# A change to a kernel

A Trainium2 kernel in raw Bass. Each change is traced through the code before it is run; then its result is given, and at the end why.

## The inputs

From the reference program:

~~~python
kernel_name = 'mk_flamingo_gated_d2_seqx_r4_67ae4e'
~~~

The reference program's inputs, by name, type and shape:

~~~text
x: float32 [16, 128, 256]
ctx_1024: float32 [16, 128, 256]
mask_BxS_ik0: int32 [16, 128]
g_xattn: float32 [2]
g_ffn: float32 [2]
L0_xattn_Wq: float32 [256, 256]
L0_xattn_bq: float32 [256]
L0_xattn_Wk: float32 [256, 256]
L0_xattn_bk: float32 [256]
L0_xattn_Wv: float32 [256, 256]
L0_xattn_bv: float32 [256]
L0_xattn_Wo: float32 [256, 256]
L0_xattn_bo: float32 [256]
L0_ffn_Wg: float32 [16, 256]
L0_ffn_W1: float32 [16, 256, 256]
L0_ffn_W2: float32 [16, 128, 256]
L0_ffn_Ws1: float32 [256, 512]
L0_ffn_Ws2: float32 [256, 256]
L1_xattn_Wq: float32 [256, 256]
L1_xattn_bq: float32 [256]
L1_xattn_Wk: float32 [256, 256]
L1_xattn_bk: float32 [256]
L1_xattn_Wv: float32 [256, 256]
L1_xattn_bv: float32 [256]
L1_xattn_Wo: float32 [256, 256]
L1_xattn_bo: float32 [256]
L1_ffn_router_w: float32 [256, 8]
L1_ffn_router_b: float32 [8]
L1_ffn_W1: float32 [8, 256, 1024]
L1_ffn_b1: float32 [8, 1024]
L1_ffn_W2: float32 [8, 1024, 256]
L1_ffn_b2: float32 [8, 256]
~~~

## The kernel

This version passes the check below. Parts that the changes do not touch are left out, as marked.

~~~python
from contextlib import ExitStack
import concourse.bass as bass
from concourse import mybir
F32 = mybir.dt.float32
BF16 = mybir.dt.bfloat16
I32 = mybir.dt.int32
U16 = mybir.dt.uint16
ALU = mybir.AluOpType
ACT = mybir.ActivationFunctionType
AX = mybir.AxisListType
P = 128
T = 16
D = 256
KT = D // P
H = 16
HD = D // H
GH = 4
G = H // GH
VB = 3 * HD
# ... lines 20 to 23 left out
EPS = 1e-5
# ... lines 25 to 36 left out
class Tile:
    def __init__(self, r, off, unroll=2):
        self.r, self.off, self.unroll = r, off, unroll
    def plus(self, k):
        return Tile(self.r, self.off + k, self.unroll)
    @property
    def v(self):
        return self.unroll * self.r + self.off
    @property
    def par(self):
        return self.off % 2
    @property
    def half(self):
        return self.unroll // 2 * self.r + self.off // 2
    @property
    def quarter(self):
        assert self.unroll == 4
        return self.r + self.off // 4
def column_of(ap, n):
    return ap[:, n.v % T:n.v % T + 1]
def at(ap, i):
    return ap[:, bass.ds(i, 1), :].rearrange("p a d -> p (a d)")
def need(eng, sem, v):
    if isinstance(v, int) and v <= 0:
        return
    eng.wait_ge(sem, v)
# ... lines 63 to 84 left out
class Gate:
    def __init__(self, eng, passed):
        self.eng, self.passed, self.count, self.trips = eng, passed, 0, 1
    def __call__(self, *waits):
        for sem, v in waits:
            need(self.eng, sem, v)
# ... lines 91 to 106 left out
def inside(t, k):
    return not isinstance(t.v, int) or 0 <= t.v + k < T
# ... lines 109 to 138 left out
def build(nc, A, out):
    with ExitStack() as ctx:
        def sb(name, shape, dt=F32):
            return ctx.enter_context(nc.sbuf_tensor(name, shape, dt))
        def sem(name):
            return ctx.enter_context(nc.semaphore(name))
        def sem2(name):
            return [sem(f"{name}{i}") for i in range(2)]
        bank = [ctx.enter_context(nc.psum_tensor(f"bank{i}", [P, 512], F32)) for i in range(8)]
# ... lines 148 to 154 stand in the diff
        rb = sb("rb", [P, 8])
# ... lines 156 to 161 stand in the diff
        vareps = [sb(f"vareps{i}", [P, 1]) for i in range(2)]
        rstd = [sb(f"rstd{i}", [P, 1]) for i in range(2)]
        kept_rstd = sb("kept_rstd", [P, T])
        kept_shift = sb("kept_shift", [P, T])
        row = sb("row", [P, 2, T])
        slot = sb("slot", [P, 2, T], I32)
        best = sb("best", [P, 2, T])
        slot_pair = sb("slot_pair", [P, 2, 4], I32)
        taken = sb("taken", [P, 16])
        tail = sb("tail", [P, 16], I32)
        blank = sb("blank", [P, 2 * D + 2 * TAG], BF16)
        zeros = blank[:, 0:2 * D]
        choice = sb("choice", [P, 16 * 19 + 10])
        top = sb("top", [P, 2, 8])
        place = sb("place", [P, 2, 8], mybir.dt.uint32)
        gsel = sb("gsel", [P, 2, T])
        slot_now = sb("slot_now", [P, 2], I32)
        tile_row = sb("tile_row", [P, 48], I32)
        tile_expert = sb("tile_expert", [P, 48], I32)
        tile_code = sb("tile_code", [P, SLOT_TILES[1]])
        ident = cf[:, 0:128]
        parity = cf[:, 128:130]
        first_e = cf[:, 136:152]
        starts = cf[:, 160:208]
# ... lines 186 to 191 stand in the diff
        work = sb("work", [P, WORK])
        used = [0]
        def part(cols):
            v = work[:, used[0]:used[0] + cols]
            used[0] += cols
            return v
        xn = [part(D) for _ in range(4)]
        xnT = [part(KT * P) for _ in range(4)]
# ... lines 200 to 203 left out
        qT = [part(KT * P) for _ in range(2)]
        vpad = [part(H // 2 * VB) for _ in range(2)]
# ... lines 206 to 233 left out
        rows_in = [v.bitcast(I32).rearrange("p (i d) -> p i d", i=2) for v in rows_tagged]
# ... lines 235 to 247 left out
        whom = whom.bitcast(I32)
# ... lines 249 to 264 left out
        qmask = arena[:, o:o + 2 * T * P].bitcast(I32)
        bias32 = arena[:, o + 2 * T * P:o + 2 * T * P + 8 * D].bitcast(F32)
        o = 7 * 2 * SLAB[1] + SLAB[1]
        qrow = arena[:, o:o + T * P].rearrange("p (t q) -> p t q", t=T)
# ... lines 269 to 280 left out
        xg = [nc.dram_tensor(f"xg{L}", [EXPERTS[L] * REGION + SPARE[L] * P, w], dt, kind="Internal").ap()
              for L, (w, dt) in enumerate(((2 * D, BF16), (D + TAG, I32)))]
        y = nc.dram_tensor("y0", [SLOT_TILES[0] * P, D], F32, kind="Internal").ap()
        const_in = sem("const_in")
        cf_in, cb_in, stairs_in, gate_in, mask_in = sem("cf_in"), sem("cb_in"), sem("stairs_in"), sem("gate_in"), sem("mask_in")
        wat_in = {n: sem("wat_in_" + n) for n in "qkvo"}
        bv_in = sem("bv_in")
        ctx_in, x_in = sem2("ctx_in"), sem2("x_in")
        stage_in = sem2("stage_in")
        sw_in = sem("sw_in")
        zero_set, zero_out = sem("zero_set"), sem("zero_out")
        set_ok, half_set = sem("set_ok"), sem("half_set")
        ones_ok = sem("ones_ok")
        st_ok, mv_ok, ve_ok, rstd_ok, xn_ok, pe_T, xnT_ok = (
            sem2(s) for s in ("st_ok", "mv_ok", "ve_ok", "rstd_ok", "xn_ok", "pe_T", "xnT_ok"))
        pe_k, pe_v, pe_q = sem("pe_k"), sem("pe_v"), sem("pe_q")
        k_ok, v_ok, q_ok = sem("k_ok"), sem("v_ok"), sem("q_ok")
        bias_ok, row_ok, qrow_ok = sem("bias_ok"), sem("row_ok"), sem("qrow_ok")
        pe_s, mx_ok, mh_ok, ml_ok, pe_mt, mt_ok = (sem(s) for s in ("pe_s", "mx_ok", "mh_ok", "ml_ok", "pe_mt", "mt_ok"))
        pe_e, exp_ok, pe_pv = sem("pe_e"), sem("exp_ok"), sem("pe_pv")
        ln_ok, rs_ok, o_ok, pe_o, x_ok = (sem(s) for s in ("ln_ok", "rs_ok", "o_ok", "pe_o", "x_ok"))
        hi_ok, lo_ok = sem2("hi_ok"), sem2("lo_ok")
        ahead_in, ahead_hi, ahead_lo = sem("ahead_in"), sem("ahead_hi"), sem("ahead_lo")
        pe_lg, lg_ok, kept_ok, xr_ok, xshi_ok, xs_ok = (
            sem(s) for s in ("pe_lg", "lg_ok", "kept_ok", "xr_ok", "xshi_ok", "xs_ok"))
        dve_link = sem("dve_link")
        picked, both_ok, pe_rank, rank_read, pair_ok = (
            sem(s) for s in ("picked", "both_ok", "pe_rank", "rank_read", "pair_ok"))
        expo_ok, m_ok, slot_ok, tail_ok = (sem(s) for s in ("expo_ok", "m_ok", "slot_ok", "tail_ok"))
        tail_out = sem2("tail_out")
        xthi_ok, xt_ok, index_ok = sem("xthi_ok"), sem("xt_ok"), sem("index_ok")
        scattered = sem2("scattered")
        sh_up, sh_sig, sh_h, sh_hi, sh_lo, sh_dn, sh_x = (
            sem("sh_" + s) for s in ("up", "sig", "h", "hi", "lo", "dn", "x"))
        sws_ok = sem("sws_ok")
        ex = [{s: sem(f"ex{L}_{s}") for s in
               ("rows0", "rows1", "pe_rT", "rT", "up", "upb", "sig", "h", "ha", "hi", "lo", "dn", "y") + (() if L else ("out0", "out1"))}
              for L in range(2)]
        got = sem("got")
        blank_ok, code_ok, less_ok, fade_ok, tag_ok = (sem(s) for s in ("blank_ok", "code_ok", "less_ok", "fade_ok", "tag_ok"))
        tags_read, same_ok, inverse_ok, weight_ok, scaled = (
            sem(s) for s in ("tags_read", "same_ok", "inverse_ok", "weight_ok", "scaled"))
        added = [sem(f"added{i}") for i in range(4)]
        half_ok, cx_ok = sem("half_ok"), sem("cx_ok")
        now_ok = sem("now_ok")
        b2_in = sem("b2_in")
        stored = sem2("stored")
        gate_sem = {e: sem("gate_" + e) for e in ("act", "dve", "pe", "pool", "sp")}
        def fill_tails(eng, L, first, n, done):
            regs = [eng.alloc_register(f"tail{L}_{first}_{i}") for i in range(4)]
            for e in range(first, first + n, 4):
                eng.reg_load(regs, tail[0:1, e:e + 4])
                for r in regs:
                    after = nc.s_assert_within(eng.snap(r), 0, EXPERTS[L] * REGION - P,
                                               skip_runtime_bounds_check_because="a region has P rows more than tokens")
                    eng.dma_start(xg[L][bass.ds(after, P), :], blank[:].bitcast(I32) if L else zeros).then_inc(done, 16)
        block = ctx.enter_context(nc.Block())
        @block.sync
        def _(sp):
            small = [(wr[:].rearrange("p k e -> p (k e)"), A["wr"]), (b1[:], A["b1"]),
                     (rb[:], A["L1_ffn_router_b"].partition_broadcast(P))]
            assert len(small) == SMALL
            def load_x(t):
                sp.dma_start(at(x, t.v), A["x"][bass.ds(t.v, 1)].rearrange("a p d -> (a p) d")).then_inc(x_in[t.par], 16)
            def load_ctx(L, t):
                n = t.plus(T * L)
                need(sp, pe_v, n.v - 1)
                sp.dma_start(ctxT[t.par], A["ctxT"][bass.ds(t.v, 1)].rearrange("a p d -> (a p) d")).then_inc(ctx_in[t.par], 16)
            def load_stage(L, step):
                for tile, half, n in staged(L, step):
# ... lines 351 to 354 left out
                    sp.dma_start(stage[:, c], A[f"slab{L}"][tile][:, c]).then_inc(stage_in[half], 16)
            def load_ahead_stage(step):
                tile, half, k = AHEAD[step]
                need(sp, ahead_lo, k)
                sp.dma_start(stage[:, slab_half(1, 1)], A["slab1"][tile][:, slab_half(1, half)]).then_inc(ahead_in, 16)
            def load_wat(L, n):
                i = "qkvo".index(n)
                sp.dma_start(wat[:, i].rearrange("p k d -> p (k d)"), A[f"wat{L}"][i]).then_inc(wat_in[n], 16)
            def store(t):
                need(sp, x_ok, t.v + T + 1)
                sp.dma_start(out[bass.ds(t.v * P, P), :], at(x, t.v)).then_inc(stored[t.par], 16)
            def load_bias(L):
                need(sp, bias_ok, 2 * L)
                sp.dma_start(bias32, A[f"bias{L}"].partition_broadcast(P)).then_inc(bv_in, 16)
            load_x(Tile(0, 0))
            sp.dma_start(cf[:], A["cf"]).then_inc(cf_in, 16)
# ... lines 371 to 373 left out
            sp.dma_start(cb[:].bitcast(U16), A["cb"]).then_inc(cb_in, 16)
            sp.dma_start(stairs.bitcast(U16), A["stairs"]).then_inc(stairs_in, 16)
            load_wat(0, "q")
            sp.dma_start(gates[:], A["gates"].partition_broadcast(P)).then_inc(gate_in, 16)
# ... lines 378 to 384 left out
            for L in range(2):
# ... lines 386 to 391 left out
                def attend(t, L=L):
# ... lines 393 to 401 left out
                    if L == 0 and t.v == 3:
                        sp.dma_start(sstage, A["shared_w"]).then_inc(sw_in, 16)
# ... lines 404 to 408 left out
                    sp.dma_start(xg[L][bass.ds(some * t.v + EXPERTS[L] * REGION, some), :],
                                 blank[some * t.par:some * t.par + some, :].bitcast(I32) if L else zeros[0:some, :]).then_inc(zero_out, 16)
# ... lines 411 to 442 left out
                        sp.dma_start((rows_in if L else rows0)[J.par][:, i, :], xg[L][bass.ds(row_of(J, i), P), :]).then_inc(s[f"rows{J.par}"], 16)
                def load_ahead(J, L=L, load_rows=load_rows):
                    if not isinstance(J.v, int) or J.v + 2 < SLOT_TILES[L] // 2:
                        load_rows(J.plus(2))
                load_rows(Tile(0, 0))
                load_rows(Tile(0, 1))
                if L == 0:
# ... lines 450 to 455 stand in the diff
                tiles(sp, SLOT_TILES[L] // 2, 2, 2, load_ahead)
            for s in stored:
                sp.wait_ge(s, 16 * T // 2)
        @block.gpsimd
        def _(pool):
            gate = Gate(pool, gate_sem["pool"])
            pool.memset(zeros[:], 0.0).then_inc(zero_set, 1)
            pool.memset(mhalf[:], -0.5).then_inc(half_set, 1)
            pool.wait_ge(half_set, 1)
            pool.memset(blank[:, 2 * D:2 * D + 2 * TAG], 0.0).then_inc(half_set, 1)
# ... lines 466 to 471 stand in the diff
                for tile, half, n in staged(L, step):
                    c = slab_half(L, half)
                    pool.wait_ge(hi_ok[half], n + 1)
                    if L and tile == 7:
                        pool.wait_ge(q_ok, T + T // 2 * (half + 1))
                    pool.tensor_tensor(wlo[L][:, tile, c], stage[:, c], whi[L][:, tile, c], ALU.subtract).then_inc(lo_ok[half], 1)
            def split_ahead(step):
                tile, half, k = AHEAD[step]
                c = slab_half(1, half)
# ... lines 481 to 486 left out
            def fetch(t):
# ... lines 488 to 490 left out
                pool.tensor_copy(slot_now[:].unsqueeze(2), slot[:, :, bass.ds(t.v, 1)]).then_inc(now_ok, 1)
# ... lines 492 to 499 left out
            def low_turned(t):
                need(pool, xnT_ok[1], t.v + 1)
                gate((xthi_ok, t.v + 1))
                pool.tensor_tensor(at(xT, t.v)[:, KT * P:], xnT[2 + t.par], at(xT, t.v)[:, 0:KT * P], ALU.subtract).then_inc(xt_ok, 1)
# ... lines 504 to 506 left out
            def scatter(L, t):
# ... lines 508 to 511 left out
                for c in range(2):
                    pool.indirect_dma_start(xg[L], bass.IndirectOffsetOnAxis(ap=slot_pair[:, c, t.v % 4:t.v % 4 + 1], axis=0),
                                            xs_tagged[t.par].bitcast(I32) if L else xs[t.par][:, 0:2 * D], None).then_inc(scattered[t.par], 16)
# ... lines 515 to 520 left out
            def add_rows(j):
# ... lines 522 to 524 left out
                pool.indirect_dma_start(out, bass.IndirectOffsetOnAxis(ap=whom[:, j:j + 1], axis=0), yrow[j % 4 // 2][:, j % 2, :], None,
                                        compute_op=ALU.add).then_inc(added[j % 4], 16)
            for L in range(2):
                if L:
                    pool.wait_ge(cf_in, 16)
                    pool.tensor_copy(blank[:, 2 * D:2 * D + 2].bitcast(F32), ids[:, T:T + 1]).then_inc(blank_ok, 1)
                    for o in range(2):
                        pool.wait_ge(ex[0][f"out{o}"], 16 * SLOT_TILES[0] // 4)
# ... lines 533 to 539 stand in the diff
                power(0, Tile(0, T * L + 1))
                if L:
                    fetch(Tile(0, 2))
                def attend(t, L=L):
                    made, sent = rows_at(t), rows_sent(t)
                    jobs = staged(L, t.v - 1) if 1 <= t.v < T else []
                    if inside(t, -1) and t.v < T:
                        if jobs or L == 0:
# ... lines 548 to 602 left out
        def _(act):
            gate = Gate(act, gate_sem["act"])
            def keys(L, t):
                n = t.plus(T * L)
                need(act, pe_k, n.v + 1)
                need(act, pe_e, 4 * n.v - 4)
                for a in range(2):
                    i = act.activation(kbd[t.par][:, :, a, :], bank[6][:, 0:D].rearrange("p (m t) -> p m t", m=KT), ACT.Copy,
                                       scale=parity[:, a:a + 1])
                i.then_inc(k_ok, 1)
            def values(L, t):
                n = t.plus(T * L)
                need(act, pe_v, n.v + 1)
                if inside(t, 1):
                    need(act, pe_k, n.v + 2)
# ... lines 618 to 626 stand in the diff
                need(act, pe_T[w], n.v + 1)
                need(act, pe_lg if w else pe_q, n.v - 1)
                if w == 0 and inside(t, -4):
                    need(act, pe_T[1], n.v - 3)
                if w and L == 0:
                    need(act, xt_ok, t.v - 1)
                    gate((pe_T[1], t.v + 1))
                    act.activation(at(xT, t.v)[:, 0:KT * P], bank[5][:, D:2 * D], ACT.Copy).then_inc(xthi_ok, 1)
                act.activation(xnT[2 * w + t.par], bank[5][:, w * D:(w + 1) * D], ACT.Copy).then_inc(xnT_ok[w], 1)
            def high_rows(L, t):
                n = t.plus(T * L)
                gate((kept_ok, n.v + 1), (xs_ok, n.v), (scattered[t.par], 32 * n.half))
                act.activation(xr, at(x, t.v), ACT.Identity, scale=kept_rstd[:, bass.ds(t.v, 1)],
# ... lines 640 to 645 left out
            def max_copy(L, t):
                n = t.plus(T * L)
                need(act, pe_mt, n.v + 1)
                need(act, pe_e, 4 * n.v)
# ... lines 650 to 657 left out
            def exps(L, t):
                n = t.plus(T * L)
                for i in range(4):
                    need(act, pe_e, 4 * n.v + i + 1)
# ... lines 662 to 674 left out
                need(act, sh_dn, t.v - 1)
                act.activation(sh_hhi[t.par], sh_hid[t.par], ACT.Copy).then_inc(sh_hi, 1)
            def shared(pair):
                for q in pair:
                    shared_gate(q)
                for q in pair:
                    shared_high(q)
            def split_hi(L, tile, half, n):
# ... lines 683 to 689 stand in the diff
                tile, half, k = AHEAD[step]
                act.wait_ge(ahead_in, 16 * (k + 1))
                act.activation(whi[1][:, tile, slab_half(1, half)], stage[:, slab_half(1, 1)], ACT.Copy).then_inc(ahead_hi, 1)
            act.wait_ge(gate_in, 16)
            act.activation(tgate[:], gates[:], ACT.Tanh).then_inc(set_ok, 1)
            act.wait_ge(cf_in, 16)
            for L in range(2):
                act.add_instruction(mybir.InstLoadActFuncSet(name=nc.get_next_instruction_name(), act_func_set_id=LN_EXP, ins=[], outs=[]))
                if L == 0:
                    xnT_copy(0, L, Tile(0, 0))
# ... lines 700 to 707 stand in the diff
                def attend(t, L=L):
                    rows = rows_at(t)
                    if inside(t, 1):
                        xnT_copy(0, L, t.plus(1))
                    if inside(t, -3) and t.v < T + 1:
                        xnT_copy(1, L, t.plus(-3))
                    if t.v == T + 1:
                        xnT_copy(1, L, t.plus(-2))
# ... lines 716 to 723 left out
                    if L and t.v >= 7 and (t.v % 2 or t.v >= T):
                        fade({T: 10, T + 1: 12, T + 2: 14}.get(t.v, t.v - 7))
                    last = 0 if t.v < T else len(rows) if L else 1
                    for k in rows[:last]:
                        high_rows(L, k)
                    if L == 0 and t.v >= T:
                        shared(pair_of(2 * (t.v - T) + 2))
                        for k in rows[1:2]:
# ... lines 732 to 739 stand in the diff
                            high_rows(L, k)
                        exps(L, t)
                        for i, job in enumerate(staged(L, t.v)):
                            split_hi(L, *job)
                            if t.v == T - 1 and i == 0:
                                inverse_sums(L, t)
                        if L == 0 and t.v in AHEAD:
                            split_ahead(t.v)
# ... lines 748 to 805 left out
        def _(dve):
            gate = Gate(dve, gate_sem["dve"])
            links = [0]
            def link(i):
                links[0] += 1
                i.then_inc(dve_link, 1)
                dve.wait_ge(dve_link, links[0])
            def moments(w, L, t, *waits):
                n = t.plus(T * L)
                gate(*waits)
                dve.bn_stats(stats[w][:], at(x, t.v)).then_inc(st_ok[w], 1)
                gate((st_ok[w], n.v + 1))
                dve.bn_aggr(meanvar[w][:], stats[w][:]).then_inc(mv_ok[w], 1)
                need(dve, mv_ok[w], n.v + 1)
                dve.tensor_scalar(vareps[w][:], meanvar[w][:, 1:2], EPS, None, ALU.add).then_inc(ve_ok[w], 1)
            def normalise(w, L, t):
                n = t.plus(T * L)
                need(dve, rstd_ok[w], n.v + 1)
                need(dve, pe_T[w], n.v - 1)
                over = column_of(kept_rstd, t) if w else rstd[w][:]
                dve.tensor_scalar(xn[2 * w + t.par], at(x, t.v), meanvar[w][:, 0:1], over, ALU.subtract,
                                  ALU.mult).then_inc(xn_ok[w], 1)
                if w:
                    dve.tensor_scalar(column_of(kept_shift, t), meanvar[w][:, 0:1], over, -1.0, ALU.mult,
                                      ALU.mult).then_inc(kept_ok, 1)
            def scores(L, t):
# ... lines 832 to 834 left out
                    if i == 1:
                        need(dve, mx_ok, 4 * n.v + 1)
                    dve.tensor_reduce(rowmax[:, i, :], bank[i][:].rearrange("p (c t) -> p c t", c=GH), AX.X, ALU.max).then_inc(mx_ok, 1)
                to = mrow.rearrange("p (i c) -> p i c", i=4)
                need(dve, mx_ok, 4 * n.v + 4)
                need(dve, pe_mt, n.v)
                dve.tensor_scalar(to[:, :, 0:GH], rowmax, -1.0, None, ALU.mult).then_inc(mh_ok, 1)
# ... lines 842 to 853 stand in the diff
                need(dve, pe_o, n.v)
                link(dve.scalar_tensor_tensor(out=oT, in0=bank[4][:, D:2 * D], scalar=-1.0, in1=rsum, op0=ALU.mult, op1=ALU.mult))
                link(dve.scalar_tensor_tensor(out=rsum, in0=bank[4][:, 0:D], scalar=tgate[:, L:L + 1], in1=rsum, op0=ALU.mult,
                                              op1=ALU.mult))
                dve.scalar_tensor_tensor(out=oT, in0=oT, scalar=2.0, in1=rsum, op0=ALU.add, op1=ALU.mult).then_inc(o_ok, 1)
            def residual(L, t):
                n = t.plus(T * L)
                need(dve, pe_o, n.v + 1)
                dve.tensor_tensor(at(x, t.v), bank[7][:, 0:D], at(x, t.v), ALU.add).then_inc(x_ok, 1)
            def bias_high(L, half):
                c = slice(2 * D * half, 2 * D * (half + 1))
                if half:
                    dve.wait_ge(set_ok, 1)
                    link(dve.tensor_scalar(bias32[:, 3 * D:4 * D], bias32[:, 3 * D:4 * D], tgate[:, L:L + 1], None, ALU.mult))
                else:
                    dve.wait_ge(bv_in, 16 * (L + 1))
                link(dve.tensor_copy(bias3[:, c], bias32[:, c]))
                dve.tensor_tensor(bias32[:, c], bias32[:, c], bias3[:, c], ALU.subtract).then_inc(dve_link, 1)
                links[0] += 1
            def bias_low(L, half):
                c = slice(2 * D * half, 2 * D * (half + 1))
                dve.wait_ge(dve_link, links[0])
                dve.tensor_copy(bias3[32:64, c], bias32[32:64, c])
                link(dve.tensor_copy(bias3[64:128, c], bias32[64:128, c]))
                link(dve.tensor_tensor(bias32[64:128, c], bias32[64:128, c], bias3[64:128, c], ALU.subtract))
                dve.tensor_copy(bias3[64:128, c], bias32[64:128, c]).then_inc(bias_ok, 1)
            def combine(t):
                need(dve, got, 32 * (t.v + 1))
                for c, done in enumerate((half_ok, cx_ok)):
                    dve.scalar_tensor_tensor(out=at(x, t.v), in0=gathered[t.par][c], scalar=gsel[:, c, bass.ds(t.v, 1)],
                                             in1=at(x, t.v), op0=ALU.mult, op1=ALU.add).then_inc(done, 1)
                    if c == 0:
                        need(dve, half_ok, t.v + 1)
            def logits(L, t):
# ... lines 888 to 890 left out
                if L == 0:
                    dve.tensor_scalar(pair, bank[7][:, D:D + E], 0.0, None, ALU.add)
                    dve.tensor_scalar(at(logit.rearrange("p (t e) -> p t e", t=T), t.v), bank[7][:, D:D + E], 0.0, None,
                                      ALU.add).then_inc(lg_ok, 1)
                else:
                    dve.tensor_tensor(pair, bank[7][:, D:D + E], rb[:], ALU.add).then_inc(lg_ok, 1)
            def choose(L, t, part):
# ... lines 898 to 900 left out
                if part < 2:
# ... lines 902 to 905 left out
                    if part:
                        link(dve.tensor_copy(m, place[:, :, 0:2].rearrange("p t c -> p c t")))
                        link(dve.tensor_tensor(oh, first_e[:, 0:E].unsqueeze(1).unsqueeze(1).to_broadcast([P, 2, 2, E]),
                                               m.unsqueeze(3).to_broadcast([P, 2, 2, E]), ALU.is_equal))
                        dve.tensor_tensor(both.rearrange("p (t e) -> p t e", t=2), oh[:, 0], oh[:, 1], ALU.add).then_inc(both_ok, 1)
                        if L:
                            dve.tensor_scalar(tags[:, t.v:t.v + 2, 1], m[:, 0, :], -1.0, float(E), ALU.mult, ALU.add)
                            need(dve, fade_ok, t.half)
                            dve.tensor_tensor(less, top[:, :, 1], top[:, :, 0], ALU.subtract).then_inc(less_ok, 1)
                        else:
                            dve.tensor_scalar(best[:, :, t.v:t.v + 2], top[:, :, 0:2].rearrange("p t c -> p c t"), 1.0, None, ALU.mult)
                elif part == 2:
                    need(dve, pe_rank, n.half + 1)
                    link(dve.tensor_tensor(rank, bank[7][:, D + 32:D + 32 + 2 * E].rearrange("p (t e) -> p t e", t=2),
                                           taken[:, 0:E].unsqueeze(1).to_broadcast([P, 2, E]), ALU.add))
                    dve.tensor_tensor(taken[:, 0:E], taken[:, 0:E], bank[7][:, D + 96:D + 96 + E], ALU.add).then_inc(rank_read, 1)
                else:
                    link(dve.tensor_tensor(prod, oh, rank.unsqueeze(1).to_broadcast([P, 2, 2, E]), ALU.mult))
                    link(dve.tensor_reduce(m3, prod, AX.X, ALU.add))
# ... lines 925 to 927 left out
                    if L == 0:
                        dve.tensor_scalar(row[:, :, t.v:t.v + 2], m3, 1.0, None, ALU.mult).then_inc(row_ok, 1)
            def shared_h(t):
                need(dve, sh_sig, t.v + 1)
                need(dve, sh_lo, t.v - 1)
                dve.tensor_tensor(sh_hid[t.par], bank[t.par][:, 0:2 * P], sh_act[t.par], ALU.mult).then_inc(sh_h, 1)
# ... lines 934 to 936 left out
            def shared_x(t):
                need(dve, sh_dn, t.v + 1)
                need(dve, xr_ok, t.v + 1)
                dve.scalar_tensor_tensor(out=at(x, t.v), in0=bank[2 + t.par][:, 0:D], scalar=tgate[:, 2:3],
                                         in1=at(x, t.v), op0=ALU.mult, op1=ALU.add).then_inc(sh_x, 1)
# ... lines 942 to 950 left out
            for L in range(2):
# ... lines 952 to 957 left out
                t0, t1 = Tile(0, 0), Tile(0, 1)
                if L == 0:
                    pads()
                    moments(0, L, t0, loaded(t0))
                    bias_high(L, 0)
                    normalise(0, L, t0)
                    bias_low(L, 0)
                    moments(0, L, t1, loaded(t1))
                    bias_high(L, 1)
                    normalise(0, L, t1)
                    bias_low(L, 1)
                    dve.wait_ge(cf_in, 16)
                    link(dve.tensor_copy(taken[:, 0:EXPERTS[L]], region[:, 0:EXPERTS[L]]))
                else:
# ... lines 972 to 979 stand in the diff
                    pads()
                    dve.memset(tags.rearrange("p t k -> p (t k)"), 0.0).then_inc(dve_link, 1)
                    links[0] += 1
                    dve.wait_ge(dve_link, links[0])
                    dve.tensor_copy(tags[:, :, 0], ids[:, 0:T])
                    combine(t0)
                    moments(0, L, t0, loaded(t0))
                    normalise(0, L, t0)
                    combine(t1)
# ... lines 989 to 1005 stand in the diff
                        combine(t.plus(2))
                    if inside(t, 2):
                        moments(0, L, t.plus(2), loaded(t.plus(2)))
                    if inside(t, -2) and t.v < T:
                        moments(1, L, t.plus(-2), (x_ok, t.v + T * L - 1))
                    if inside(t, 2):
                        normalise(0, L, t.plus(2))
# ... lines 1013 to 1058 left out
                count, whole = small[8][:, 0:E], small[9].bitcast(I32)[:, 0:E]
                link(dve.tensor_tensor(count, taken[:, 0:E], region[:, 0:E], ALU.subtract))
                link(dve.tensor_scalar(whole, count, float(P - 1), None, ALU.add))
# ... lines 1062 to 1064 left out
                link(dve.tensor_scalar(count, ends[0], -1.0, float(REGION), ALU.mult, ALU.add))
                step, a = 1, 0
                while step < E:
                    dve.tensor_copy(ends[1 - a][:, 0:step], ends[a][:, 0:step])
                    link(dve.tensor_tensor(ends[1 - a][:, step:E], ends[a][:, step:E], ends[a][:, 0:E - step], ALU.add))
# ... lines 1070 to 1073 left out
                link(dve.tensor_tensor(over, starts[:, 0:nj].unsqueeze(2).to_broadcast([P, nj, E]),
                                       ends[a].unsqueeze(1).to_broadcast([P, nj, E]), ALU.is_ge))
                link(dve.tensor_tensor(skip, over, count.unsqueeze(1).to_broadcast([P, nj, E]), ALU.mult))
                te_f, row_f = rtmp[0][:, 512:512 + nj], rtmp[0][:, 576:576 + nj]
                dve.tensor_reduce(te_f, over, AX.X, ALU.add)
                link(dve.tensor_reduce(row_f, skip, AX.X, ALU.add))
                dve.tensor_scalar(tile_expert[:, 0:nj], te_f, float(E - 1), None, ALU.min)
                link(dve.tensor_tensor(row_f, row_f, starts[:, 0:nj], ALU.add))
# ... lines 1082 to 1089 left out
                if L:
                    dve.tensor_scalar(tile_code[:], te_f, -1.0, float(E), ALU.mult, ALU.add).then_inc(code_ok, 1)
                def weights_begin(L=L, E=E, small=small):
                    dve.tensor_tensor(small[1], best[:, 1, :], best[:, 0, :], ALU.subtract).then_inc(m_ok, 1)
                    if L == 0:
                        dve.tensor_tensor(rtmp[0][:, 0:T * E].rearrange("p (t e) -> p t e", t=T),
                                          logit.rearrange("p (t e) -> p t e", t=T),
                                          best[:, 0, :].unsqueeze(2).to_broadcast([P, T, E]), ALU.subtract).then_inc(m_ok, 1)
                def weights_end(L=L, E=E, small=small):
                    if L == 0:
                        dve.wait_ge(expo_ok, 2)
                        link(dve.tensor_reduce(small[3], rtmp[1][:, 0:T * E].rearrange("p (t e) -> p t e", t=T), AX.X, ALU.add))
                    else:
                        dve.wait_ge(expo_ok, 3)
                        link(dve.tensor_scalar(small[3], small[2], 1.0, None, ALU.add))
                    link(dve.reciprocal(small[3], small[3]))
                    link(dve.tensor_scalar(gsel[:, 0, :], small[3], tgate[:, 2 + L:3 + L], None, ALU.mult))
                    dve.tensor_tensor(gsel[:, 1, :], gsel[:, 0, :], small[2], ALU.mult)
                def slots_begin(E=E, count=count, over=before_row(2), skip=before_row(3)):
                    rows_f = row[:].rearrange("p c t -> p (c t)")
                    link(dve.tensor_tensor(over, rows_f.unsqueeze(2).to_broadcast([P, 2 * T, E - 1]),
                                           region[:, 1:E].unsqueeze(1).to_broadcast([P, 2 * T, E - 1]), ALU.is_ge))
                    link(dve.tensor_tensor(skip, over, count[:, 0:E - 1].unsqueeze(1).to_broadcast([P, 2 * T, E - 1]), ALU.mult))
                def slots_end(L=L, skip=before_row(3)):
                    link(dve.tensor_reduce(rtmp[0][:, 640:640 + 2 * T], skip, AX.X, ALU.add))
# ... lines 1115 to 1128 left out
                def result(j, L=L, s=s, number=number):
                    need(dve, s["dn"], j.v + 1)
                    J = j.off % 4 // 2
                    if L == 0:
                        need(dve, s[f"out{J}"], 16 * j.quarter)
                    to = yrow[J][:, j.par, :]
                    if L and isinstance(j.v, int) and j.v == 0:
                        dve.wait_ge(b2_in, 16)
                    if L == 0:
                        dve.tensor_copy(to, bank[6 + j.par][:, 0:D]).then_inc(s["y"], 1)
                    else:
                        dve.tensor_tensor(yraw[j.par], bank[6 + j.par][:, 0:D], column(b2.rearrange("p e d -> p (e d)"), 0, number[j.off][1], 7 * D, D), ALU.add).then_inc(s["y"], 1)
# ... lines 1141 to 1143 left out
                        dve.tensor_scalar(to, yraw[j.par], weight[:, bass.ds(j.v, 1)], tgate[:, 3:4], ALU.mult, ALU.mult).then_inc(scaled, 1)
                def weigh(j, s=s):
# ... lines 1146 to 1151 left out
                    dve.tensor_scalar(inv, fade, 1.0, None, ALU.add).then_inc(inverse_ok, 1)
# ... lines 1153 to 1158 left out
                    dve.tensor_tensor(weight[:, c], weight[:, c], inv, ALU.mult).then_inc(weight_ok, 1)
                def expert0(j, s=s, result=result):
# ... lines 1161 to 1165 left out
                    dve.tensor_tensor(hid0[q], bank[2 + q][:, 0:P], sig0[q], ALU.mult).then_inc(s["h"], 1)
# ... lines 1167 to 1171 left out
                def expert1(j, s=s, result=result, experts=experts, number=number):
# ... lines 1173 to 1183 left out
                    for m in range(4):
                        i = dve.tensor_scalar(hid[j.par][:, m * P:(m + 1) * P], bank[2 + 2 * j.par][:, m * P:(m + 1) * P],
                                              column(b1, m, e, 7 * F1 // P, 1), 0.0, ALU.add, ALU.max)
# ... lines 1187 to 1207 left out
        def _(pe):
# ... lines 1209 to 1214 left out
            def proj_k(L, t):
                n = t.plus(T * L)
                need(pe, ctx_in[t.par], 16 * (n.half + 1))
                need(pe, q_ok, n.v)
                for m in range(KT):
                    to = bank[6][:, m * P:(m + 1) * P]
                    for k in range(KT):
                        pe.matmul(to, wat[:, 1, k, m * P:(m + 1) * P], ctxT[t.par][:, k * P:(k + 1) * P], start=(k == 0), stop=False)
                    i = pe.matmul(to, bias3[:, D + m * P:D + (m + 1) * P], terms, start=False, stop=True)
                i.then_inc(pe_k, 1)
            def proj_v(L, t):
                n = t.plus(T * L)
                need(pe, ctx_in[t.par], 16 * (n.half + 1))
                need(pe, q_ok, n.v + 1)
                to = bank[6][:, D:2 * D]
                for k in range(KT):
                    pe.matmul(to, ctxT[t.par][:, k * P:(k + 1) * P], wat[:, 2, k, :], start=(k == 0), stop=False)
                pe.matmul(to, terms, bias3[:, 2 * D:3 * D], start=False, stop=True).then_inc(pe_v, 1)
            def proj_q(L, t):
                n = t.plus(T * L)
                need(pe, xnT_ok[0], n.v + 1)
                need(pe, k_ok, n.v + 1)
                need(pe, v_ok, n.v)
                for m in range(KT):
# ... lines 1239 to 1245 stand in the diff
            def hide(turned, last):
                for b in range(4):
                    for i in range(4):
                        first = turned * STAIR + 96 - 32 * b
                        mm = pe.matmul(bank[i][:].rearrange("p (c t) -> p c t", c=GH)[:, :, strip(b)], stairs[strip(i), first:first + P],
                                       identb[strip(i), strip(i)].unsqueeze(1).to_broadcast([32, GH, 32]), start=False,
                                       stop=(last and b == 3), skip_group_check=True)
                        if last and b == 3:
                            mm.then_inc(pe_s, 1)
            def score(L, t):
                n = t.plus(T * L)
                need(pe, q_ok, n.v + 1)
                need(pe, k_ok, n.v + 1)
                need(pe, exp_ok, 4 * n.v)
                for m in range(KT):
                    for i in range(4):
                        mm = pe.matmul(bank[i][:, m * D:(m + 1) * D], qT[t.par][strip(i), m * P:(m + 1) * P],
# ... lines 1263 to 1276 left out
            def score_turned(L, t):
                n = t.plus(T * L)
                need(pe, ml_ok, n.v + 1)
                for c in range(GH):
                    for i in range(4):
                        pe.matmul(bank[i][:, c * P:(c + 1) * P], kbd[t.par][strip(i), c // 2, c % 2, :],
                                  qT[t.par][strip(i), c // 2 * P:(c // 2 + 1) * P], start=(c == 0), stop=False, skip_group_check=True)
                if L == 0:
                    hide(1, False)
            def less_max(L, t):
                n = t.plus(T * L)
                need(pe, mt_ok, n.v + 1)
                for c in range(GH):
                    for i in range(4):
                        mm = pe.matmul(bank[i][:, c * P:(c + 1) * P], pick[strip(i), c * P:(c + 1) * P], mT[strip(i), :], start=False,
                                       stop=(c == GH - 1), skip_group_check=True)
                        if c == GH - 1:
                            mm.then_inc(pe_e, 1)
            def weigh_v(L, t):
# ... lines 1296 to 1299 left out
                for c in range(GH):
                    m, a = c // 2, c % 2
                    for part_ in range(2):
                        out_cols = slice(part_ * D + m * P, part_ * D + (m + 1) * P)
                        for i in range(4):
                            w = vpad[t.par][:, (m * GH + i) * VB:(m * GH + i + 1) * VB] if part_ == 0 else onesv
                            mm = pe.matmul(bank[4][strip(i), out_cols], w[:, a * HD:a * HD + 32], probT[i][:, c * P:(c + 1) * P],
# ... lines 1307 to 1312 left out
            def proj_o(L, t):
# ... lines 1314 to 1317 left out
                pe.matmul(bank[7][:, 0:D], terms, bias3[:, 3 * D:4 * D], start=False, stop=True).then_inc(pe_o, 1)
# ... lines 1319 to 1350 left out
            def shared_up(t):
# ... lines 1352 to 1356 left out
                xt = at(xT, t.v)
# ... lines 1358 to 1370 left out
            for L in range(2):
                t0, t1 = Tile(0, 0), Tile(0, 1)
                idle(12)
                if L == 0:
                    pe.wait_ge(cf_in, 16)
                    turn_x(0, L, t0)
                    pe.wait_ge(cb_in, 16)
                pe.wait_ge(wat_in["k"], 16 * (L + 1))
                pe.wait_ge(bias_ok, 2 * L + 1)
                proj_k(L, t0)
                if L:
                    idle(12)
# ... lines 1383 to 1388 stand in the diff
                proj_v(L, t0)
                proj_k(L, t1)
                need(pe, xnT_ok[0], T * L + 1)
                turn_x(0, L, t1)
                pe.wait_ge(wat_in["o"], 16 * (L + 1))
                if L == 0:
                    pe.wait_ge(const_in, 16 * SMALL)
# ... lines 1396 to 1471 left out
                def turn_rows(j, s=s, rows=rows1 if L else rows0):
                    J = j.off % 4 // 2
                    need(pe, s[f"rows{J}"], 32 * (j.quarter + 1))
                    need(pe, s["rT"], j.v - 1)
                    to = bank[j.par][:, 0:2 * P].bitcast(BF16)
                    for c in range(4):
                        i = pe.transpose(to[:, c * P:(c + 1) * P], rows[J][:, j.par, c * P:(c + 1) * P], identb)
# ... lines 1479 to 1483 left out
                def up(e, j, L, m, k, to):
                    c = m * P + k * (2 * SLAB[1] if L else 2 * F0)
                    hi, lo = (rowsT[j.off % 4][:, i * P:(i + 1) * P] for i in (k, KT + k))
                    for q, (w, v) in enumerate(((w_hi, hi), (w_hi, lo), (w_lo, hi))):
                        i = pe.matmul(to, column(w, c, e, most, P), v, start=(k == 0 and q == 0),
# ... lines 1489 to 1587 left out
def laid_out(inputs):
    import numpy as np
    v = {k: np.asarray(a) for k, a in inputs.items()}
    c = np.ascontiguousarray
# ... lines 1592 to 1594 left out
    f["gates"] = c(np.concatenate([v["g_xattn"], v["g_ffn"]]))
    for L in range(2):
        f[f"bias{L}"] = c(np.concatenate([v[f"L{L}_xattn_b{n}"] for n in "qkvo"]))
    def down(w):
        return w.reshape(KT, P, -1).transpose(1, 0, 2)
    f["ctxT"] = c(v["ctx_1024"].reshape(T, P, KT, P).transpose(0, 3, 2, 1).reshape(T, P, KT * P))
    for L in range(2):
        w = [v[f"L{L}_xattn_W{n}"] for n in "qkvo"]
        if L:
            w = [a.T for a in w]
# ... lines 1605 to 1610 stand in the diff
    f["slab1"] = c(np.concatenate([v["L1_ffn_W1"].reshape(16, P, F1),
                                   v["L1_ffn_W2"].reshape(16, 4, P, D).transpose(0, 2, 1, 3).reshape(16, P, 4 * D)], 2))
    f["shared_w"] = c(np.concatenate([down(v["L0_ffn_Ws1"]).reshape(P, -1), down(v["L0_ffn_Ws2"]).reshape(P, -1)], 1))
    p, q = np.arange(P)[:, None], np.arange(P)[None, :]
# ... lines 1615 to 1621 stand in the diff
                                np.broadcast_to((p % 32 == 0) & (p < 96), (P, P))], 1).astype(np.float32).view(np.uint16)[:, 1::2])
    j, u = p % 32, np.arange(STAIR)[None, :] - 96
    f["stairs"] = c(np.concatenate([np.where(u < j, NEG, 0.0), np.where(u > j, NEG, 0.0)], 1).astype(np.float32).view(np.uint16)[:, 1::2])
    return f
def kernel(**inputs):
    import concourse.bacc as bacc
    from concourse.bass_utils import run_bass_kernel_spmd
    nc = bacc.Bacc("TRN2", target_bir_lowering=False, num_devices=1)
# ... lines 1630 to 1636 left out
    return r.results[0]["out_x"][:T * P].reshape(T, P, D)
~~~

## The check

Each version is built for the chip and then run in the instruction-level simulator with its race detector on. The run must end, and the outputs must be finite and agree with the reference within bounds. A version can fail by a data race, a semaphore race, a deadlock, NaN or inf, wrong values, a read of memory that it has not written, or a refusal by the build. The simulator fills memory that was never written with NaN and refuses most reads of bytes that still belong to an earlier tile.

## Change 1, to the kernel above

~~~diff
--- before.py
+++ after.py
@@ -148,7 +148,7 @@
         x = sb("x", [P, T, D])
         arena = sb("arena", [P, 65536], BF16)
         wat = sb("wat", [P, 4, KT, D])
-        cf = sb("cf", [P, 224 + VB + T + 1])
+        cf = sb("cf", [P, 224 + VB + T + 2])
         cb = sb("cb", [P, CB * P], BF16)
         bias3 = sb("bias3", [P, 4 * D], BF16)
         wr = sb("wr", [P, KT, 24])
@@ -156,6 +156,9 @@
         gates = sb("gates", [P, 4])
         tgate = sb("tgate", [P, 4])
         mhalf = sb("mhalf", [P, 1])
+        asked = sb("asked", [P, T], I32)
+        shown = sb("shown", [P, T])
+        bare = sb("bare", [P, 1])
         b1 = sb("b1", [P, 8 * F1 // P])
         stats = [sb(f"stats{i}", [P, 6]) for i in range(2)]
         meanvar = [sb(f"meanvar{i}", [P, 2]) for i in range(2)]
@@ -186,6 +189,7 @@
         region = cf[:, 208:224]
         onesv = cf[:, 224:224 + VB]
         ids = cf[:, 224 + VB:224 + VB + T + 1]
+        selected = cf[:, 224 + VB + T + 1:224 + VB + T + 2]
         identb, onesb, earlier = (cb[:, i * P:(i + 1) * P] for i in range(3))
         pick = cb[:, 3 * P:7 * P]
         terms = cb[:, 7 * P:8 * P]
@@ -296,6 +300,7 @@
         pe_k, pe_v, pe_q = sem("pe_k"), sem("pe_v"), sem("pe_q")
         k_ok, v_ok, q_ok = sem("k_ok"), sem("v_ok"), sem("q_ok")
         bias_ok, row_ok, qrow_ok = sem("bias_ok"), sem("row_ok"), sem("qrow_ok")
+        bare_ok = sem("bare_ok")
         pe_s, mx_ok, mh_ok, ml_ok, pe_mt, mt_ok = (sem(s) for s in ("pe_s", "mx_ok", "mh_ok", "ml_ok", "pe_mt", "mt_ok"))
         pe_e, exp_ok, pe_pv = sem("pe_e"), sem("exp_ok"), sem("pe_pv")
         ln_ok, rs_ok, o_ok, pe_o, x_ok = (sem(s) for s in ("ln_ok", "rs_ok", "o_ok", "pe_o", "x_ok"))
@@ -450,6 +455,7 @@
                     sp.wait_ge(sh_up, T)
                     load_bias(1)
                     sp.dma_start(qmask, A["qmask"].partition_broadcast(P)).then_inc(mask_in, 16)
+                    sp.dma_start(asked[:], A["qmask_rows"]).then_inc(mask_in, 16)
                 if L:
                     sp.wait_ge(code_ok, 1)
                     sp.dma_start(b2, A["L1_ffn_b2"].rearrange("e d -> (e d)").partition_broadcast(P).rearrange("p (e d) -> p e d", e=8)).then_inc(b2_in, 16)
@@ -466,6 +472,11 @@
             pool.wait_ge(half_set, 2)
             def power(w, n):
                 need(pool, ve_ok[w], n.v + 1)
+                if w == 0 and n.v >= T:
+                    pool.tensor_tensor(bare[:], vareps[w][:], mhalf[:], ALU.pow).then_inc(bare_ok, 1)
+                    pool.wait_ge(bare_ok, n.v - T + 1)
+                    pool.tensor_tensor(rstd[w][:], bare[:], column_of(shown, n), ALU.mult).then_inc(rstd_ok[w], 1)
+                    return
                 to = column_of(kept_rstd, n) if w else rstd[w][:]
                 pool.tensor_tensor(to, vareps[w][:], mhalf[:], ALU.pow).then_inc(rstd_ok[w], 1)
             def split_lo(L, step):
@@ -533,7 +544,7 @@
                     pool.wait_ge(index_ok, 1)
                     fetch(Tile(0, 0))
                     pool.wait_ge(bias_ok, 4)
-                    pool.wait_ge(qrow_ok, 1)
+                    pool.wait_ge(qrow_ok, 2)
                 power(0, Tile(0, T * L))
                 if L:
                     fetch(Tile(0, 1))
@@ -618,9 +629,10 @@
                 need(act, pe_pv, n.v - 1)
                 act.activation(vpad[t.par].rearrange("p (n c w) -> p n c w", c=3, w=HD)[:, :, 0:3:2, :],
                                bank[6][:, D:2 * D].rearrange("p (n c w) -> p n c w", c=2, w=HD), ACT.Copy).then_inc(v_ok, 1)
-            def queries(t):
-                need(act, pe_q, t.v + 1)
-                need(act, pe_e, 4 * t.v - 4)
+            def queries(L, t):
+                n = t.plus(T * L)
+                need(act, pe_q, n.v + 1)
+                need(act, pe_e, 4 * n.v - 4)
                 act.activation(qT[t.par], bank[6][:, 0:D], ACT.Copy, scale=1.0 / 4).then_inc(q_ok, 1)
             def xnT_copy(w, L, t):
                 n = t.plus(T * L)
@@ -683,7 +695,7 @@
                 c = slab_half(L, half)
                 act.wait_ge(stage_in[half], 16 * (n + 1))
                 if L and tile in (6, 7):
-                    act.wait_ge(qrow_ok, 1)
+                    act.wait_ge(qrow_ok, 2)
                     act.wait_ge(bias_ok, 4)
                 act.activation(whi[L][:, tile, c], stage[:, c], ACT.Copy).then_inc(hi_ok[half], 1)
             def split_ahead(step):
@@ -700,8 +712,7 @@
                 keys(L, Tile(0, 0))
                 if L:
                     xnT_copy(0, L, Tile(0, 0))
-                else:
-                    queries(Tile(0, 0))
+                queries(L, Tile(0, 0))
                 def fade(k):
                     need(act, less_ok, k // 2 + 1)
                     act.activation(tags[:, k:k + 2, 2], less, ACT.Exp).then_inc(fade_ok, 1)
@@ -732,8 +743,8 @@
                             high_rows(L, k)
                     if inside(t, -1) and t.v < T:
                         inverse_sums(L, t.plus(-1))
-                    if L == 0 and inside(t, 1):
-                        queries(t.plus(1))
+                    if inside(t, 1):
+                        queries(L, t.plus(1))
                     if inside(t, 0):
                         max_copy(L, t)
                         for k in rows:
@@ -842,12 +853,6 @@
                 need(dve, mh_ok, n.v + 1)
                 dve.scalar_tensor_tensor(out=to[:, :, GH:2 * GH], in0=rowmax, scalar=-1.0, in1=to[:, :, 0:GH], op0=ALU.mult,
                                          op1=ALU.subtract).then_inc(ml_ok, 1)
-            def queries(t):
-                n = t.plus(T)
-                need(dve, pe_q, n.v + 1)
-                need(dve, pe_e, 4 * n.v - 4)
-                dve.tensor_tensor(qT[t.par].rearrange("p (m q) -> p m q", m=KT), bank[6][:, 0:D].rearrange("p (m q) -> p m q", m=KT),
-                                  at(qrow, t.v).unsqueeze(1).to_broadcast([P, KT, P]), ALU.mult).then_inc(q_ok, 1)
             def divide(L, t):
                 n = t.plus(T * L)
                 need(dve, rs_ok, n.v + 1)
@@ -972,8 +977,9 @@
                     for half in range(2):
                         bias_high(L, half)
                         bias_low(L, half)
-                    dve.wait_ge(mask_in, 16)
-                    dve.tensor_scalar(qrow.rearrange("p t q -> p (t q)"), qmask, 0.0, 0.25, ALU.not_equal, ALU.mult).then_inc(qrow_ok, 1)
+                    dve.wait_ge(mask_in, 32)
+                    dve.tensor_scalar(shown[:], asked[:], 0.0, None, ALU.not_equal).then_inc(qrow_ok, 1)
+                    dve.tensor_scalar(qrow.rearrange("p t q -> p (t q)"), qmask, 0.0, selected, ALU.not_equal, ALU.mult).then_inc(qrow_ok, 1)
                     for o in range(2):
                         dve.wait_ge(ex[0][f"out{o}"], 16 * SLOT_TILES[0] // 4)
                     link(dve.tensor_copy(taken[:, 0:EXPERTS[L]], region[:, 0:EXPERTS[L]]))
@@ -989,17 +995,12 @@
                     moments(0, L, t1, loaded(t1))
                     normalise(0, L, t1)
                 dve.wait_ge(ones_ok, 3 * (L + 1))
-                if L:
-                    dve.wait_ge(qrow_ok, 1)
-                    queries(t0)
                 def attend(t, L=L, loaded=loaded):
                     def last(k, *parts):
                         for part in parts:
                             choose(L, Tile(0, k), part)
                     if inside(t, 0):
                         scores(L, t)
-                    if L and inside(t, 1):
-                        queries(t.plus(1))
                     if inside(t, -1) and t.v < T:
                         divide(L, t.plus(-1))
                     if L and inside(t, 2):
@@ -1239,7 +1240,7 @@
                     to = bank[6][:, m * P:(m + 1) * P]
                     for k in range(KT):
                         pe.matmul(to, wat[:, 0, k, m * P:(m + 1) * P], xnT[t.par][:, k * P:(k + 1) * P], start=(k == 0), stop=False)
-                    i = pe.matmul(to, bias3[:, m * P:(m + 1) * P], terms, start=False, stop=True)
+                    i = pe.matmul(to, bias3[:, m * P:(m + 1) * P], at(qrow, t.v) if L else terms, start=False, stop=True)
                 i.then_inc(pe_q, 1)
             def strip(i):
                 return slice(32 * i, 32 * i + 32)
@@ -1383,6 +1384,8 @@
                     turn_x(0, L, t0)
                     idle(4)
                 pe.wait_ge(wat_in["q"], 16 * (L + 1))
+                if L:
+                    pe.wait_ge(qrow_ok, 2)
                 proj_q(L, t0)
                 pe.wait_ge(wat_in["v"], 16 * (L + 1))
                 pe.wait_ge(bias_ok, 2 * L + 2)
@@ -1605,6 +1608,7 @@
         f[f"wat{L}"] = c(np.stack([down(a).reshape(P, -1) for a in w]))
     f["wr"] = c(np.concatenate([down(v["L0_ffn_Wg"].T), down(v["L1_ffn_router_w"])], 2).reshape(P, -1))
     f["qmask"] = c(v["mask_BxS_ik0"].reshape(-1))
+    f["qmask_rows"] = c(v["mask_BxS_ik0"].reshape(T, P).T)
     f["b1"] = c(v["L1_ffn_b1"].reshape(8, F1 // P, P).transpose(2, 0, 1).reshape(P, -1))
     f["slab0"] = c(np.concatenate([v["L0_ffn_W1"].reshape(16, KT, P, 2 * F0).transpose(0, 2, 1, 3).reshape(16, P, -1),
                                    v["L0_ffn_W2"]], 2))
@@ -1615,7 +1619,8 @@
     f["cf"] = c(np.concatenate([np.eye(P), p // HD % 2 == np.arange(8)[None, :], np.broadcast_to(np.arange(16), (P, 16)),
                                 np.broadcast_to(8 - np.arange(8), (P, 8)), np.broadcast_to(128 * np.arange(48), (P, 48)),
                                 np.broadcast_to(REGION * np.arange(16), (P, 16)),
-                                np.broadcast_to(np.arange(VB) // HD != 1, (P, VB)), P * np.arange(T + 1)[None, :] + p],
+                                np.broadcast_to(np.arange(VB) // HD != 1, (P, VB)), P * np.arange(T + 1)[None, :] + p,
+                                (p % 32 == 0) & (p < 96)],
                                1).astype(np.float32))
     pick = np.concatenate([np.broadcast_to((p % 32 == i) | (p % 32 == i + GH), (P, P)) for i in range(GH)], 1)
     f["cb"] = c(np.concatenate([np.eye(P), np.ones((P, P)), p < q, pick,
~~~

### Trace

1. The diff, in order.
   - `cf` grows by one column.
   - New SBUF tensors are `asked` [P,16] I32, `shown` [P,16] and `bare` [P,1].
   - `selected` names the new last column of `cf`.
   - Semaphore `bare_ok` is added.
   - SP loads `qmask_rows` into `asked` on `mask_in`.
   - Pool's `power` gains a layer-1 branch through `bare` and `shown`, and its entry wait becomes `qrow_ok` 2.
   - ACT's `queries` serves both layers: it reads bank 6, writes `qT` and counts on `q_ok`. The tile 6 and 7 wait becomes `qrow_ok` 2.
   - DVE loses `queries` and its waits on `pe_q`, `pe_e` and `qrow_ok`. It writes `shown` and then `qrow`, after `mask_in` 32.
   - PE's `proj_q` uses `at(qrow, t.v)` as the moving operand of the bias matmul in layer 1, after a wait on `qrow_ok` 2.
   - The host adds `qmask_rows` and the extra `cf` column.

2. Does the `cf` layout agree? The host pieces are 128+8+16+8+48+16 = 224, then VB = 48, then T+1 = 17, then 1. `ids` ends at 224+VB+T+1, and `selected` is exactly the next column. Its value `(p % 32 == 0) & (p < 96)` is the expression visible at the end of the `cb` list, where `terms` is the last visible slice. It is [P,1], which concatenates. The widths match at 290 columns.

3. Is the algebra the same? Before, q = (W·xn + b)·mask·0.25. Now `rstd` is multiplied by 0 or 1, so `normalise` gives xn·mask. The bias term is `bias3` against `selected`·mask, which has ones at rows 0, 32 and 64 where the token is kept. ACT then scales by `1.0 / 4`. Since `shown` is indexed by partition and tile, it must hold token t·128+p. `reshape(T, P).T` puts that token at [p, t], matching `out[bass.ds(t.v * P, P)]`. Masked rows give an exact 0 as before.
   Would the mask leak into the second normalisation? With w = 1, `power` skips the new branch and writes `kept_rstd`. It does not.

4. `mask_in`: two DMAs of 16 each. Can a partial mix satisfy the wait? The Trainium skill (DMA page) warns that two DMAs in flight on one semaphore may meet a smaller threshold early. Here the wait is for 32, the full total of both, so every share has landed. `asked` is read only after it.

5. `qrow_ok`: two DVE increments, from `shown` and then `qrow`. The printed waiters all ask for 2: Pool before `power(0, Tile(0, T * L))`, ACT at tiles 6 and 7, and PE before `proj_q(L, t0)`. None of these can pass with only one of the writes done. Pool's reads of `shown` and PE's reads of `qrow` follow from it. The DVE scalar `selected` is fp32 [P,1] in SBUF, and DVE waited on `cf_in` 16 in layer 0. The Trainium skill's VectorE page allows a [P,1] operand as a scalar.

6. `bare`: first trip n = 16. `need(ve_ok[0], 17)`, pow writes `bare` and raises `bare_ok` to 1; the wait is for 16-16+1 = 1; the multiply reads column 0 of `shown`, writes `rstd[0]` and raises `rstd_ok[0]` to 17. A middle trip n = 24 waits for 9, and the last, n = 31, waits for 16. Exactly one `rstd_ok` increment per tile remains, as `normalise` expects (n.v+1).
   Can the next pow overwrite `bare` while the old multiply reads it? The next pow needs `ve_ok[0]` n+2. DVE reaches that only through `moments(0, t+1)`, which follows `normalise(0, t)` in its stream, and that waits for `rstd_ok[0]` n+1, raised by the multiply itself. The same chain protects `vareps[0]`: it is not rewritten until the pow that read it is done. `rstd[0]` is rewritten only after a `ve_ok` raised behind the earlier normalise on DVE. All three are ordered.
   Both Pool operations have SBUF operands only, so no PSUM rule applies. The read of `bare` follows a semaphore wait.

7. `qrow` now has a different reader. Who overwrites it? It occupies 2048 elements from 7·2·SLAB+SLAB in the arena, and Pool's split of tile 7 waits for `q_ok` at 16+8·(half+1): 24, then 32. With ACT counting, 24 means `queries` for tiles 0 to 7 ran after `pe_q` 24, hence PE finished reading those `qrow` tiles. 32 covers tiles 8 to 15. The last matmul of `proj_q` carries `pe_q`, and the Trainium skill's tensor page says matmuls complete in program order. The definitions of `slab_half` and `wlo` are among the left-out lines, but the threshold still means the same tiles.

8. Bank 6 and `qT`. In layer 1, ACT reads `bank[6][:, 0:D]` after `pe_q` n+1. The following writer, `proj_v`, waits for `q_ok` n+1, and `proj_k` of the next tile waits for `q_ok` n for its own n. `proj_q` waits for `k_ok` n+1 and `v_ok` n, so neither of ACT's other reads overlaps it. ACT's write of `qT[t.par]` waits for `pe_e` 4n-4, which is `less_max` of tile n-2, issued on PE behind `score_turned` of that tile, the last reader of that half. The bound is unchanged.

9. Could the added ACT wait close a cycle in layer 1? At the start, PE issues `proj_k(t0)`, the turn, `proj_q(t0)` and then `proj_v`. ACT issues `keys`, `xnT_copy` and `queries`. Each step is fed by the previous one. `qrow` is made by DVE before its first `moments`, and Pool already waited for it, so the new PE wait adds no loop.
   In `attend(t)`, ACT meets `fade(t.v-7)` and `inverse_sums(t-1)` before `queries(t+1)`. Does `fade` wait on a DVE result that needs a later query? DVE's `divide(t-1)` needs `rs_ok` from an `inverse_sums` that already stood after this `fade`, so `less_ok` must come from DVE work ahead of that divide. Within that span DVE needs only `scores(t)`, and q(t) was made in ACT's `attend(t-1)`.
   `proj_q(t+1)` needs `xnT_copy(0, t+1)`, earlier in the same ACT trip, and `normalise(0, t+1)`, done in DVE's `attend(t-1)`. At t = 14, q(15) needs nothing after itself. Parts of PE's trip are left out; no printed line forms a cycle.

10. Do the removed DVE waits leave another access bare? `scores` keeps `pe_mt`; `normalise` keeps `rstd_ok` and `pe_T`; `divide` keeps `rs_ok` and `pe_o`; `combine` keeps `got`. None of the printed accesses relied on `pe_q` or `pe_e` through the deleted function. The removed wait on `qrow_ok` guarded only DVE's read of `qrow`, which is gone.

11. The bias matmul operands are `bias3` bf16 [128,128] and `qrow` bf16 [128,128], both in SBUF, into the same fp32 columns with `start=False`. The shape equals that of `terms`. SBUF growth is 4+64+64+4 = 136 bytes per partition; the total cannot be formed.

12. No fault follows from the printed lines. The riskiest new access is PE's read of `qrow` in the arena that Pool later overwrites; it is closed by `pool.wait_ge(q_ok, T + T // 2 * (half + 1))`, since ACT raises `q_ok` only after `pe_q`. The forecast is a clean run with matching values; what risk remains is in the unseen PE order and the space total.

Verdict before the run: it passes the check (chance of passing: 83 in 100).

### Result

The version passed the check. It also gave the right result on a Trainium2 chip.

## Why change 1 passed

A near version was refused by the build:

~~~text
AssertionError: tensor_scalar on nc.gpsimd: op0=add and op1=pow must each be one of bypass, add, subtract, mult, max, min, is_equal, is_gt, is_ge, is_le, is_lt, the Pool engine's TENSOR_SCALAR op set (neuron-cc: NCC_IXCG966 "Instruction engine check failed (Pool)"; a bit-vector op pair is a Vector-engine-only form there, NCC_IBIR766). not_equal and the bit-vector ops run on nc.vector.tensor_scalar; divide, pow, mod and abs_max on neither engine's tensor_scalar
  line 1638, in kernel: build(nc, args, o)
  line 463, in build: @block.gpsimd
  line 545, in _: power(0, Tile(0, T * L))
[cut]
~~~

From that version to this one:

~~~diff
--- before.py
+++ after.py
@@ -159,4 +159,5 @@
         asked = sb("asked", [P, T], I32)
         shown = sb("shown", [P, T])
+        bare = sb("bare", [P, 1])
         b1 = sb("b1", [P, 8 * F1 // P])
         stats = [sb(f"stats{i}", [P, 6]) for i in range(2)]
@@ -300,4 +301,5 @@
         k_ok, v_ok, q_ok = sem("k_ok"), sem("v_ok"), sem("q_ok")
         bias_ok, row_ok, qrow_ok = sem("bias_ok"), sem("row_ok"), sem("qrow_ok")
+        bare_ok = sem("bare_ok")
         pe_s, mx_ok, mh_ok, ml_ok, pe_mt, mt_ok = (sem(s) for s in ("pe_s", "mx_ok", "mh_ok", "ml_ok", "pe_mt", "mt_ok"))
         pe_e, exp_ok, pe_pv = sem("pe_e"), sem("exp_ok"), sem("pe_pv")
@@ -470,11 +472,12 @@
             pool.wait_ge(half_set, 2)
             def power(w, n):
+                need(pool, ve_ok[w], n.v + 1)
                 if w == 0 and n.v >= T:
-                    need(pool, ve_ok[w], n.v - T + 1)
-                    pool.tensor_scalar(rstd[w][:], vareps[w][:], -0.5, column_of(shown, n), ALU.pow, ALU.mult).then_inc(rstd_ok[w], 1)
+                    pool.tensor_tensor(bare[:], vareps[w][:], mhalf[:], ALU.pow).then_inc(bare_ok, 1)
+                    pool.wait_ge(bare_ok, n.v - T + 1)
+                    pool.tensor_tensor(rstd[w][:], bare[:], column_of(shown, n), ALU.mult).then_inc(rstd_ok[w], 1)
                     return
-                need(pool, mv_ok[w], n.v + 1)
                 to = column_of(kept_rstd, n) if w else rstd[w][:]
-                pool.tensor_scalar(to, meanvar[w][:, 1:2], EPS, -0.5, ALU.add, ALU.pow).then_inc(rstd_ok[w], 1)
+                pool.tensor_tensor(to, vareps[w][:], mhalf[:], ALU.pow).then_inc(rstd_ok[w], 1)
             def split_lo(L, step):
                 for tile, half, n in staged(L, step):
@@ -825,7 +828,6 @@
                 gate((st_ok[w], n.v + 1))
                 dve.bn_aggr(meanvar[w][:], stats[w][:]).then_inc(mv_ok[w], 1)
-                if w == 0 and L:
-                    need(dve, mv_ok[w], n.v + 1)
-                    dve.tensor_scalar(vareps[w][:], meanvar[w][:, 1:2], EPS, None, ALU.add).then_inc(ve_ok[w], 1)
+                need(dve, mv_ok[w], n.v + 1)
+                dve.tensor_scalar(vareps[w][:], meanvar[w][:, 1:2], EPS, None, ALU.add).then_inc(ve_ok[w], 1)
             def normalise(w, L, t):
                 n = t.plus(T * L)
~~~

The near version broke in Pool's `power`, at its unmasked line, which layer 0 reaches first. The rule comes from the message: on `nc.gpsimd`, a `tensor_scalar` op must be in the Pool engine's TENSOR_SCALAR set, which lacks `pow`.

The near version's `power` issued `tensor_scalar` with `ALU.add, ALU.pow` (the form the message names, from `power(0, Tile(0, T * L))`), and its masked branch used `ALU.pow, ALU.mult`. The build stopped at the first. The second also names `pow`, but was not reached.

The passing version issues `pool.tensor_tensor(bare[:], vareps[w][:], mhalf[:], ALU.pow)` and then a `tensor_tensor` multiply by `column_of(shown, n)`. DVE adds EPS into `vareps` for both w and both layers, so `need(pool, ve_ok[w], n.v + 1)` counts 17 to 32 in layer 1.

Splitting the work adds a read of `bare` right after its write; `pool.wait_ge(bare_ok, n.v - T + 1)` orders it, with 1 for n = 16 and 16 for n = 31. The mask column is complete first: `dve.wait_ge(mask_in, 32)` takes both DMAs, and Pool waits for `qrow_ok` 2.

The trace in hindsight. Step 6 settled the order of the split, by following `bare`, its counts and its reuse; steps 4 and 5 closed the mask's arrival. Step 6 checked memory ("Both Pool operations have SBUF operands only") but not whether `pow` is legal on Pool; the kernel above already issues `pow` as a Pool `tensor_tensor` in a line that the change keeps, and the build's acceptance settles it. Step 7 rested on left-out `slab_half` and `wlo` definitions, and step 9 on left-out parts of PE's and ACT's loops. The pass settles the deadlock, space and value doubts for the simulator; the stated chip run showed the right result there too.

To carry over. When arithmetic on Pool is fused or split, check each op against the set allowed for that instruction form there, and check that a split's intermediate has a completion wait before its read.
